# A change to a kernel

A Trainium2 kernel in raw Bass. Each change is traced through the code before it is run; then its result is given, and at the end why.

## The kernel

This version passes the check below. Parts that the changes do not touch are left out, as marked.

~~~python
from contextlib import ExitStack
import concourse.bass as bass
from concourse import mybir
P = 128
B, L, DM = 4, 1024, 512
DI, NST, DR, DC = 1024, 16, 32, 4
H, F, FS = 1024, 512, 1024
NE, TOPK, NG, TG = 32, 4, 4, 2
CAP = 2 * (2 * 512 * TOPK // NE)
NT = B * L
SCALE, EPS = 2.0, 1e-5
ET = DI // P
KD = DM // P
KH = H // P
TT = NT // P
ST = NE * CAP // P
TPE = CAP // P
HB = 512
NEWTON = 3
ROOT = 3 + 3 * NEWTON
CHOICE = 21
ROUTE = CHOICE + 5
DROPPED = 1 << 16
TB = 32
NC = L // TB
GN = 4
NH = NST // 2
# ... lines 28 to 33 stand in the diff
F32R = mybir.dt.float32r
I32 = mybir.dt.int32
U32 = mybir.dt.uint32
AX = mybir.AxisListType.X
def after(eng, sem, value):
    if isinstance(value, int):
        if value > 0:
            eng.wait_ge(sem, value)
    else:
        assert value.min_val > 0
        eng.wait_ge(sem, value)
def turns(eng, n, body, last=False, first=1):
    for i in range(first):
        body(i)
    with eng.Fori(first, n - last) as i:
# ... lines 49 to 54 stand in the diff
        ctx.callback(self.give_back)
    def give_back(self):
        self.nc.clear_and_free_semaphores(self)
        self.nc.all_engine_barrier()
    def __call__(self, name):
        self.append(self.nc.alloc_semaphore(name))
        return self[-1]
class Steps:
    def __init__(self, eng, sem, per):
        self.eng, self.sem, self.per, self.n, self.turn = eng, sem, per, 0, 0
    def start(self, turn):
        self.turn, self.n = turn, 0
    def resume(self, turn, n):
        self.turn, self.n = turn, n
    def end(self):
        assert self.n == self.per, (self.n, self.per)
    def then(self, ins, gate=None):
        ins.then_inc(self.sem, 1)
        self.n += 1
        self.eng.wait_ge(self.sem, self.turn * self.per + self.n)
        if gate is not None:
            self.eng.sem_inc(gate, 1)
def inverse_root(st, dve, y, var, tmp):
    st.then(dve.tensor_scalar(tmp[:, 0:1], var, EPS, None, ALU.add))
    st.then(dve.tensor_scalar(tmp[:, 1:2].bitcast(I32), tmp[:, 0:1].bitcast(I32), 1, None, ALU.arith_shift_right))
    st.then(dve.tensor_scalar(y.bitcast(I32), tmp[:, 1:2].bitcast(I32), -1.0, float(0x5F3759DF), ALU.mult, ALU.add))
    for _ in range(NEWTON):
        st.then(dve.scalar_tensor_tensor(out=tmp[:, 1:2], in0=y, scalar=y, in1=tmp[:, 0:1], op0=ALU.mult, op1=ALU.mult))
        st.then(dve.tensor_scalar(tmp[:, 1:2], tmp[:, 1:2], -0.5, 1.5, ALU.mult, ALU.add))
        st.then(dve.tensor_tensor(y, y, tmp[:, 1:2], ALU.mult))
def inverse_roots(st, dve, y, var, tmp):
    st.then(dve.tensor_scalar(tmp[:, 0, :], var, EPS, None, ALU.add))
    st.then(dve.tensor_scalar(tmp[:, 1, :].bitcast(I32), tmp[:, 0, :].bitcast(I32), 1, None, ALU.arith_shift_right))
    st.then(dve.tensor_scalar(y.bitcast(I32), tmp[:, 1, :].bitcast(I32), -1.0, float(0x5F3759DF), ALU.mult, ALU.add))
    for _ in range(NEWTON):
        st.then(dve.tensor_tensor(tmp[:, 1, :], y, y, ALU.mult))
        st.then(dve.tensor_tensor(tmp[:, 1, :], tmp[:, 1, :], tmp[:, 0, :], ALU.mult))
        st.then(dve.tensor_scalar(tmp[:, 1, :], tmp[:, 1, :], -0.5, 1.5, ALU.mult, ALU.add))
# ... lines 93 to 99 stand in the diff
        USILU, XP, DT, LOG, DUT = 1, 1, ET + 1, ET + 3, ET + 5
        def z_steps(g):
            if g < ET:
                a = 1 + 3 * (g // 2) + g % 2
                return (a, a), (a + 1, a + 1)
            a = 13 + (g - ET) * 5 // 2
            if a + 3 >= Q:
                return (a, a), (a + 1, a + 1)
            if a + 3 >= Q - 1:
                return (a, a), (a + 1, a + 2)
            return (a, a + 1), (a + 2, a + 3)
        counted = {ZG * g + i: (z_steps(g)[0][i], z_steps(g)[1][i]) for g in range(Q // ZG) for i in range(ZG)}
        z_counted = [[k for k in range(Q) if counted[k][0] == s] for s in range(Q)]
        z_gated = [[k for k in range(Q) if counted[k][1] == s] for s in range(Q)]
        assert sum(map(len, z_gated)) == Q
        w_in = arena[:, 0:KD * DI].rearrange("p (k e) -> p k e", k=KD)
        w_x = sb("w_x", [P, ET, 3, XR])
        w_dts = sb("w_dt_split", [P, DI], F32R)
        conv_w = sb("conv_w", [P, ET, DC])
        conv_b = sb("conv_b", [P, ET])
        dt_b = sb("dt_b", [P, ET])
        a_neg = sb("a_neg", [P, ET, NST + 1])
        ctxT = arena[:, KD * DI:3 * KD * DI].rearrange("p (b k l) -> p b k l", b=2, k=KD)
        u = sb("u", [P, UR, L])
        xd = sb("xd", [XR, L])
        xds = sb("xd_split", [P, L], F32R)
        ebuf = sb("ebuf", [P, SR, L])
# ... lines 127 to 133 left out
        zero = sb("zero1", [P, ROW])
# ... lines 135 to 138 left out
        psX = [ctx.enter_context(nc.psum_tensor(f"psX{i}", [P, L], F32)) for i in range(2)]
        psV = ctx.enter_context(nc.psum_tensor("psV", [P, L], F32))
        psD = ctx.enter_context(nc.psum_tensor("psD", [P, HB], F32))
        psN = ctx.enter_context(nc.psum_tensor("psN", [P, HB], F32))
# ... lines 143 to 169 left out
        s_dust = [[sem(f"p1_du_stored{i}_{place}") for place in range(2)] for i in range(2)]
# ... lines 171 to 195 left out
        block = ctx.enter_context(nc.Block())
# ... lines 197 to 205 left out
        def u_at(q, start=0, size=L):
            return u[:, q % UR, start:start + size]
# ... lines 208 to 227 left out
        def _(sp):
# ... lines 229 to 254 left out
            def store_b(b, part, twin):
# ... lines 256 to 259 left out
                for k in range(P // TB):
                    band = dr["bT"][b, part]
                    diagonal = bass.AP(band.tensor, band.offset + twin * BAND * ROW + k * ET * NH,
                                       [[SKEW, TB], [TB * SKEW, 2], [1, ET * NH]])
                    sp.dma_start(diagonal, f32(bT[k::P // TB, part]).rearrange("t h j n -> t h (j n)")).then_inc(s_btst, 16)
# ... lines 265 to 270 left out
            def store_du(q):
                for part, ready in ((0, s_duhi), (1, s_dulo)):
                    sp.wait_ge(ready, q + 1)
                    sp.dma_start(dr["duT"][q, part].rearrange("t (k j) e -> (t k) j e", j=ET), f32(duT[du_place(q)][:, part]))\
                        .then_inc(s_dust[part][du_place(q)] if q < Q - 1 else early["du_last"], 16)
            def clear_b(b):
                sp.wait_ge(s_zero, 1)
                bands = dr["bT"][b].rearrange("c h z -> (c h z)").rearrange("(p r z) -> p r z", p=P, z=ROW)
                sp.dma_start(bands, zero[:].unsqueeze(1).to_broadcast([P, bands.shape[1], ROW])).then_inc(s_btz, 16)
            def zero_matrix(piece):
                sp.wait_ge(s_psx, (B - 1) * ET)
                sp.wait_ge(s_zero, 1)
                rows = f32(m0[:]).rearrange("p (r z) -> p r z", z=ROW)[:, TB // 2 + 4 * piece:TB // 2 + 4 * piece + 4]
                sp.dma_start(rows, zero[:].unsqueeze(1).to_broadcast([P, 4, ROW])).then_inc(s_mz, 16)
            def first_matrix():
                sp.wait_ge(s_mz, 16 * 4)
                sp.wait_ge(s_mzp, 1)
                sp.wait_ge(s_btst, 4 * P // TB * 16)
                for dst_, src_ in matrix_blocks(f32(m0[:]).rearrange("p (t r) -> p t r", t=TB), dr, 0, 0):
                    sp.dma_start(dst_, src_).then_inc(early["m"], 16)
            def first_du(part):
# ... lines 292 to 294 left out
                for twin in range(2):
                    sp.dma_start(f32(taps[part * 2 * TB + twin:(part + 1) * 2 * TB:2]), dr["duT"][0, twin]).then_inc(early["du"], 16)
# ... lines 297 to 347 left out
            sp.wait_ge(s_btst, 4 * P // TB * 16 * B)
# ... lines 349 to 352 left out
            for stored in s_dust:
                for place in range(2):
                    sp.wait_ge(stored[place], 16 * sum(du_place(q) == place for q in range(Q - 1)))
# ... lines 356 to 463 left out
        def _(act):
# ... lines 465 to 478 left out
            def b_head(b):
# ... lines 480 to 483 left out
                after(act, s_btst, b * 4 * P // TB * 16)
# ... lines 485 to 580 left out
        def _(dve):
# ... lines 582 to 632 left out
            def du_rest(q):
                dve.wait_ge(s_duhi, q + 1)
                after(dve, s_dust[1][du_place(q)], du_before(q) * 16)
                place = duT[du_place(q)]
                dve.tensor_tensor(place[:, 1], du_bank(q), f32(place[:, 0]), ALU.subtract).then_inc(s_dulo, 1)
# ... lines 638 to 650 left out
            def b_rest(b):
                dve.wait_ge(s_bthi, b + 1)
                after(dve, s_btst, b * 4 * P // TB * 16)
# ... lines 654 to 685 left out
            du_rest(DRAINED)
            correction(LAST - 2)
            du_rest(DRAINED + 1)
            correction(LAST - 1)
            delta(LAST - 2)
            delta(LAST - 1)
            for q in range(LAST, Q):
                correction(q)
                delta(q)
                du_rest(q - LAG)
                if q == LAST + 1:
                    b_rest(B - 1)
            for q in range(Q - LAG, Q):
                du_rest(q)
        @block.gpsimd
        def _(pool):
            def step(s):
                on_tile(s, LOG, lambda q: delta_and_du(pool, q) if q < TAIL else None)
            steps(step)
            pool.wait_ge(s_psx, Q)
            pool.memset(f32(m0[:, 0:TB * ROW // 2]), 0.0).then_inc(s_mzp, 1)
def matrix_blocks(m, dr, b, half):
    for part in range(2):
        for a in range(TB // BAND):
            band = dr["bT"][b, part, half]
            rows = bass.AP(band.tensor, band.offset + a * BAND * SKEW, [[BAND * ROW, 2 * BAND], [1, BAND * ROW]])
            p0 = part * 2 * TB + a * 2 * BAND
            yield m[p0:p0 + 2 * BAND, a * BAND:(a + 1) * BAND].rearrange("p t r -> p (t r)"), rows
def selective_scan(nc, io, dr, ident, arena, m0, duT, early):
    with ExitStack() as ctx:
        sb = lambda name, shape, dt=F32: ctx.enter_context(nc.sbuf_tensor(name, shape, dt))
        sem = Semaphores(nc, ctx)
        NU = B * ET
        SETS = NU * NST
        PARTS = 4
        CP = NC // PARTS
        CH = CP // 2
        HR = 4
        AHEAD, BEHIND = 3, 6
# ... lines 725 to 733 stand in the diff
        dl = sb("dl", [P, 2, L])
        dbu = sb("dbu", [P, 2, GN, L])
        h = sb("h", [P, HR, L])
        aux = sb("aux", [P, ET, P])
        da = [ctx.enter_context(nc.psum_tensor(f"da{i}", [P, L], F32)) for i in range(2)]
        psb = ctx.enter_context(nc.psum_tensor("psb", [P, CP, TB, GN], F32))
        psy = ctx.enter_context(nc.psum_tensor("psy", [P, ET, P], F32))
        ut = aux[:].rearrange("p t c -> p (t c)")
        def product_bank(k):
            if k < GN and k % 2:
                return psy[:].rearrange("p e (q n) -> p (e q) n", n=GN).rearrange("p (c t) n -> p c t n", t=TB)
            return psb[:]
        s_c = sem("p2_constants")
        s_gate = sem("p2_gate")
        s_zero = sem("p2_matrix_zero")
        s_m = [sem(f"p2_matrix_loaded{half}") for half in range(2)]
        s_du = [sem(f"p2_du_loaded{r}") for r in range(PARTS)]
        s_cl = [sem(f"p2_c_loaded{n}") for n in range(NST)]
        s_ld = [sem(f"p2_delta_loaded{i}") for i in range(2)]
        s_ut = sem("p2_u_loaded")
        s_szl = sem("p2_silu_loaded")
        s_gst = sem("p2_gated_stored")
        s_mm = sem("p2_input_multiplied")
        s_ev = sem("p2_input_copied")
        s_da = sem("p2_decay")
        s_scan = sem("p2_state")
        s_hc = sem("p2_state_times_c")
# ... lines 761 to 763 left out
        s_gated = sem("p2_gated")
        block = ctx.enter_context(nc.Block())
# ... lines 766 to 771 left out
        def _(sp):
# ... lines 773 to 776 left out
            def load_du(i, r):
                after(sp, s_mm, 2 * ((i - 1) * NST + NST - PARTS + r + 1) if i else 0)
                for part in range(2):
                    for twin in range(2):
                        sp.dma_start(f32(duT[part * 2 * TB + twin:(part + 1) * 2 * TB:2, r * CP:(r + 1) * CP, :]),
                                     dr["duT"][i, twin][:, r * CP:(r + 1) * CP, :]).then_inc(s_du[r], 16)
            def load_m(b, half):
                if b:
                    sp.wait_ge(s_mm, 2 * ((b * ET - 1) * NST + (half + 1) * NH))
                else:
                    sp.wait_ge(s_zero, 1)
                for dst_, src_ in matrix_blocks(f32((m0, m1)[half]).rearrange("p (t r) -> p t r", t=TB), dr, b, half):
                    sp.dma_start(dst_, src_).then_inc(s_m[half], 16)
# ... lines 790 to 792 left out
            def load_u(i):
                if i == 0:
                    sp.wait_ge(early["du_last"], 32)
# ... lines 796 to 800 left out
            def store(i):
                sp.wait_ge(s_gated, i + 1)
                sp.dma_start(dr["gated"][i // ET].rearrange("(t p) (e c) -> e p t c", p=P, c=P)[i % ET], aux[:])\
                    .then_inc(s_gst if i < NU - 1 else early["gated"], 16)
            def first_weights():
                sp.wait_ge(s_mm, 2 * ((NU - 1) * NST + NH))
                for mat, src_ in enumerate((io["w_sg"], io["w_su"])):
                    for half in range(2):
                        w0 = (2 * mat + half) * KH * HB // 2
                        sp.dma_start(arena[:, w0:w0 + KH * HB // 2].rearrange("p (k f) -> p k f", k=KH // 2),
                                     src_[:, 0:HB].rearrange("(h k p) f -> h p k f", h=2, p=P)[half]).then_inc(early["w3"][mat][half], 16)
            def first_tokens():
                sp.wait_ge(s_mm, 2 * SETS)
                sp.wait_ge(s_gst, 16 * ET)
                for t in range(2):
                    for i, src_ in enumerate((dr["gated"], io["x"])):
                        w0 = 2 * KH * HB + (2 * i + t) * H
                        sp.dma_start(arena[:, w0:w0 + H], src_.rearrange("b (t p) h -> (b t) p h", p=P)[t]).then_inc(early["x"][t], 16)
            load_delta(0)
            for n in range(FIRST):
                load_c(0, n)
            load_u(0)
            load_m(0, 1)
            for n in range(FIRST, NST):
                load_c(0, n)
            for i in range(NU):
                b = (i + 1) // ET
                turn = i % ET == ET - 1 and b < B
                turned = i % ET == 0 and i
                final = i == NU - 1
# ... lines 831 to 839 stand in the diff
                    load_u(i)
                if turned:
                    for n in range(12, NST):
# ... lines 843 to 849 stand in the diff
                        load_du(i + 1, r)
                load_silu(i)
                if final:
# ... lines 853 to 859 stand in the diff
        def _(act):
            act.dma_start(gate[:], io["g_x"].partition_broadcast(P)).then_inc(s_c, 16)
            def copy_input(k):
                if k >= SETS:
                    return
                g, r = k // GN, k % GN
                after(act, s_scan, (g - 1) * GN)
                for half in range(2):
                    act.wait_ge(s_mm, 2 * k + half + 1)
                    c0 = r * CP + half * CH
                    act.activation(dbu[:, g % 2].rearrange("p n (t c) -> p n t c", c=NC)[:, :, :, c0:c0 + CH],
                                   product_bank(k)[:, half * CH:(half + 1) * CH].rearrange("p c t n -> p n t c"),
                                   ACT.Copy).then_inc(s_ev, 1)
            def unit(i, n, k):
                if n == 0:
                    act.wait_ge(s_ld[i % 2], (i // 2) * 32 + 32)
                after(act, s_scan, k - 1)
                act.activation(da[k % 2][:, :], dl[:, i % 2, :], ACT.Exp, scale=ad[:, i % 2, n:n + 1]).then_inc(s_da, 1)
                copy_input(k + AHEAD)
                if k == GATED_AT:
                    act.wait_ge(s_c, 16)
                    act.activation(gate[:], gate[:], ACT.Tanh).then_inc(s_gate, 1)
                if n == 2:
                    after(act, s_skip, i)
                    act.activation(skip[:], ident[:], ACT.Copy, scale=ad[:, i % 2, NST:NST + 1]).then_inc(s_sk, 1)
            for k in range(AHEAD):
                copy_input(k)
            units(unit)
        @block.vector
        def _(dve):
# ... lines 890 to 904 left out
            dve.wait_ge(early["du_last"], 32)
# ... lines 906 to 908 left out
        def _(pool):
            pool.memset(f32(m1), 0.0).then_inc(s_zero, 1)
# ... lines 911 to 917 left out
        def _(pe):
            def multiply_b(k):
                i, g, r = k // NST, (k % NST) // GN, k % GN
                if g == 0:
                    if i:
                        pe.wait_ge(s_du[r], i * 64)
                    elif r == 0:
                        pe.wait_ge(early["du"], 64)
                half = k % (ET * NST) // NH
                if k == 0:
                    pe.wait_ge(early["m"], 2 * TB // BAND * 16)
                elif k % (ET * NST) in (0, NH):
                    pe.wait_ge(s_m[half], (i // ET + half) * 2 * TB // BAND * 16)
                for half in range(2):
                    after(pe, s_ev, 2 * ((k - 1 if k <= GN else k) - 1) + half + 1)
                    for j in range(half * CH, (half + 1) * CH):
                        mm = pe.matmul(product_bank(k)[:, j], duT[:, r * CP + j, :], m[g // 2][:, :, r * CP + j, g % 2 * GN:(g % 2 + 1) * GN], start=True, stop=True)
                    mm.then_inc(s_mm, 1)
            def add_state(k):
                i, n = k // NST, k % NST
                if n == 0:
                    after(pe, s_gated, i)
                pe.wait_ge(s_hc, k + 1)
                for t in range(ET):
                    mm = pe.matmul(psy[:, t, :], h[:, k % HR, t * P:(t + 1) * P], ident[:], is_transpose=True,
                                   start=(n == 0 and t % 4 == 0), stop=(n == NST - 1 and t % 4 == 3))
                mm.then_inc(s_ys, 1)
                if n == SKIPPED:
                    pe.wait_ge(s_sk, i + 1)
                    pe.wait_ge(s_ut, i * 16 + 16)
                if 0 <= n - SKIPPED < ET // 2:
                    for t in (2 * (n - SKIPPED), 2 * (n - SKIPPED) + 1):
                        mm = pe.matmul(psy[:, t, :], ut[:, t * P:(t + 1) * P], skip[:], start=False, stop=False)
                    if n == SKIPPED + ET // 2 - 1:
                        mm.then_inc(s_skip, 1)
            for k in range(SETS + BEHIND):
                if k < SETS:
                    multiply_b(k)
                if k >= BEHIND:
                    add_state(k - BEHIND)
def shared_pass(nc, io, dr, part, slots, weights, ids, xg, ident, arena, early, wsp=None, xT=None, out=None):
# ... lines 959 to 965 stand in the diff
        EG = NE // NG
# ... lines 967 to 981 stand in the diff
            psX = ps("psXT", [P, 2, 4, P])
            xt = rest[:, 0:2 * H].rearrange("p (r h) -> p r h", r=2)
            xn = sb("xn", [P, 2, H])
            psR = ps("psR", [P, HB])
            tri = sb("tri", [P, P])
            ones = sb("ones", [P, P])
            iota = sb("iota", [P, NE])
            lower = sb("lower", [P, NG, NG])
            bias = sb("bias", [P, NE])
            gw = sb("gw", [P, KH, NE])
            gate2 = sb("gate_scaled", [P, 1])
            tok = sb("tok", [P, 2], I32)
            step = sb("token_step", [P, 1], I32)
            zero = sb("zero_table", [P, NE * CAP // P], I32)
            stats, mv, root, rstd = sb("stats", [P, 12]), sb("mv", [P, 2]), sb("root", [P, 2]), sb("rstd", [P, 1])
            th, scores, sc = sb("th", [P, NE]), sb("scores", [P, NE]), sb("sc", [P, NG, EG])
            gm, gs = sb("gm", [P, NG, 8]), sb("gs", [P, NG])
            gt, eq, rank = sb("gt", [P, NG, NG]), sb("eq", [P, NG, NG]), sb("rank", [P, NG])
            m8, i8, idx = sb("m8", [P, 8]), sb("i8", [P, 8], U32), sb("idx", [P, TOPK])
            oh, ow = sb("oh", [P, TOPK, NE]), sb("ow", [P, TOPK, NE])
            mask, run = sb("mask", [P, NE]), sb("run", [P, NE])
            w4, ws = sb("w4", [P, TOPK]), sb("ws", [P, 2])
            pos, over, sf = sb("pos", [P, TOPK]), sb("over", [P, TOPK]), sb("sf", [P, TOPK])
            si = sb("si", [P, 2, TOPK], I32)
            xTf = sb("xTf", [P, 2, KH, P])
            xin = rest[:, 2 * H:4 * H].rearrange("p (r h) -> p r h", r=2)
        else:
            y = raw.rearrange("p r (k h) -> p r k h", h=H)
            si = sb("si", [P, 2, TOPK], I32)
# ... lines 1011 to 1027 left out
        if route:
# ... lines 1029 to 1037 left out
            gated = dr["gated"].rearrange("b (t p) h -> (b t) p h", p=P)
# ... lines 1039 to 1043 left out
        block = ctx.enter_context(nc.Block())
# ... lines 1045 to 1054 left out
        def _(sp):
# ... lines 1056 to 1063 left out
            if route:
                sp.wait_ge(early["gated"], 16)
            def load(t, par):
                if route:
                    sp.dma_start(xt[:, par, :], gated[t]).then_inc(s_x[par], 16)
                    sp.dma_start(xin[:, par, :], x0[t]).then_inc(s_x[par], 16)
                else:
                    sp.dma_start(xT[:, par].bitcast(F32), dr["xT"][t]).then_inc(s_x[par], 16)
            def store_transposed(t, par):
                sp.wait_ge(s_xlo, 2 * t + 2)
                sp.dma_start(dr["xT"][t], xT[:, par].bitcast(F32)).then_inc(s_xtst[par], 16)
# ... lines 1075 to 1077 left out
            def store(t, par):
                sp.wait_ge(*((s_ac, t + 1) if route else (s_sum, t * SUMS + SUMS)))
                sp.dma_start(dr["acc"][t] if route else o[t], ac[:, par, :])\
                    .then_inc(early["acc"] if route and isinstance(t, int) and t == TT - 1 else s_acst[par], 16)
            cols = slice(0, HB)
            if route:
                for half in range(2):
                    sp.wait_ge(s_wlo, half + 1)
                    sp.dma_start(raw[:, 0, halves[half]].rearrange("p (k f) -> p k f", k=KF // 2),
# ... lines 1087 to 1090 left out
            def first_expert():
                sp.wait_ge(s_wlo, 6)
                for m, src in enumerate((io["w1"], io["w3"])):
                    for half in range(2):
                        sp.dma_start(raw[:, m, halves[half]].rearrange("p (k f) -> p k f", k=KH // 2),
                                     src[0].rearrange("(h k p) f -> h p k f", h=2, p=P)[half]).then_inc(early["w4"][m][half], 16)
# ... lines 1097 to 1122 left out
            def first_ids():
# ... lines 1124 to 1126 left out
                for r in range(2 * TPE):
                    sp.dma_start(ids[:, r:r + 1], tab[r]).then_inc(early["ids"][r], 16)
# ... lines 1129 to 1135 left out
        if route:
            @block.gpsimd
            def _(pool):
                def add_x(j, par):
                    if isinstance(j, int) and j == 0:
                        pool.wait_ge(early["x"][par], 32)
# ... lines 1142 to 1170 left out
                for t in range(TPE):
                    pool.wait_ge(early["ids"][t], 16)
                    pool.sem_inc(s_carry, 1)
                    pool.indirect_dma_start(xg[:, t, :], None, dr["xn"],
                                            bass.IndirectOffsetOnAxis(ap=ids[:, t:t + 1], axis=0),
                                            bounds_check=NT - 1, oob_is_err=False).then_inc(early["gat"][t], 16)
        else:
            @block.gpsimd
            def _(pool):
                pool.memset(y, 0.0).then_inc(s_zero, 1)
                pool.wait_ge(s_zero, 1)
                pool.wait_ge(early["ob"], 16)
# ... lines 1183 to 1195 left out
        def _(pe):
            def x_transpose(t, par):
                pe.wait_ge(s_xn, t + 1)
                after(pe, s_xlo, 2 * t)
                for k in range(KH):
# ... lines 1201 to 1209 left out
            def up(dst, m, par, done):
                product(dst[:], [[xT[:, par, c, k, :] for c in range(2)] for k in range(KH)],
                        [[wsp[:, m, c, k * HB:(k + 1) * HB] for c in range(2)] for k in range(KH)], done)
            def down(t):
                pe.wait_ge(s_hlo, t + 1)
                after(pe, s_ac if route else s_half, t)
                for hb in range(H // HB):
                    product(psO[:, hb * HB:(hb + 1) * HB], [[hT[:, c, k, :] for c in range(2)] for k in range(KF)],
                            [[wsp[:, 2, c, k * H + hb * HB:k * H + (hb + 1) * HB] for c in range(2)] for k in range(KF)],
                            s_d if hb else None)
            def logits(t, par):
                for k in range(KH):
                    mm = pe.matmul(psR[:, 0:NE], xTf[:, par, k, :], gw[:, k, :], start=(k == 0), stop=(k == KH - 1))
# ... lines 1223 to 1229 left out
            def pair(j):
                for par in range(2):
# ... lines 1232 to 1235 left out
                    else:
                        if known and t == 0:
                            pe.wait_ge(early["xT"], 16)
# ... lines 1239 to 1265 left out
            def h_transpose(t):
                pe.wait_ge(s_h, t + 1)
                after(pe, s_hlo, t)
                for k in range(KF):
# ... lines 1270 to 1277 left out
        def _(act):
# ... lines 1279 to 1282 left out
            def weight_head(m):
                for half in range(2):
                    act.wait_ge(early["w3"][m][half] if m < 2 else s_raw[half], 16)
                    act.activation(wsp[:, m, 0, halves[half]], raw[:, m % 2, halves[half]], ACT.Copy).then_inc(s_whi, 1)
            def x_head(t, par, j):
# ... lines 1288 to 1290 left out
                for hb in range(2):
                    ks = slice(4 * hb, 4 * hb + 4)
                    act.activation(xT[:, par, 0, ks, :], psX[:, hb], ACT.Copy).then_inc(s_xhi, 1)
# ... lines 1294 to 1301 left out
                    if not first:
                        h_head(t - 1)
                    act.wait_ge(s_g, t + 1)
                    after(act, s_htr, t)
                    act.activation(sg[:], psG[:], ACT.Silu).then_inc(s_sg, 1)
                    if route and not last:
                        x_head(t + 1, 1 - par, j + par)
                        logit_tanh(t + 1, False)
                    if route and last:
                        expert_head(0)
            def logit_tanh(t, first):
                act.wait_ge(s_lg, t + 1)
                if not first:
                    act.wait_ge(s_ch, (t - 1) * ROUTE + 1)
                    act.wait_ge(s_posr, t)
                act.activation(th[:], psR[:, 0:NE], ACT.Tanh, scale=0.5).then_inc(s_th, 1)
            def expert_head(m):
                act.wait_ge((s_g, s_u)[m], TT)
                for half in range(2):
                    act.wait_ge(early["w4"][m][half], 16)
                    act.activation(wsp[:, m, 0, halves[half]], raw[:, m, halves[half]], ACT.Copy).then_inc(s_whi, 1)
            def h_head(t):
                act.wait_ge(s_htr, t + 1)
                after(act, s_d, t)
                act.activation(hT[:, 0], psH[:], ACT.Copy).then_inc(s_hhi, 1)
            def scaled_out(t, j, par):
                act.wait_ge(s_d, t + 1)
                after(act, s_acst[par], j * 16)
# ... lines 1330 to 1335 stand in the diff
                weight_head(2)
            else:
                act.wait_ge(early["ob"], 16)
                gate_tanh()
            turns(act, TT // 2, pair, last=True, first=2)
            if route:
                scaled_out(TT - 2, TT // 2 - 1, 0)
            h_head(TT - 1)
            if route:
                expert_head(1)
                scaled_out(TT - 1, TT // 2 - 1, 1)
        @block.vector
        def _(dve):
            f32 = lambda ap: ap.bitcast(F32)
            def x_rest(t, par):
                for hb in range(2):
                    ks = slice(4 * hb, 4 * hb + 4)
                    dve.wait_ge(s_xhi, 4 * t + 2 * (hb + 1))
                    dve.tensor_tensor(xT[:, par, 1, ks, :], psX[:, hb], f32(xT[:, par, 0, ks, :]), ALU.subtract)\
                        .then_inc(s_xlo, 1)
            def h_rest(t):
                dve.wait_ge(s_hhi, t + 1)
                dve.tensor_tensor(hT[:, 1], psH[:], f32(hT[:, 0]), ALU.subtract).then_inc(s_hlo, 1)
            def multiply(t):
                dve.wait_ge(s_sg, t + 1)
                dve.wait_ge(s_u, t + 1)
                dve.tensor_tensor(sg[:], sg[:], psU[:], ALU.mult).then_inc(s_h, 1)
# ... lines 1363 to 1470 left out
                    dve.wait_ge(s_whi, 2 * m + half + 1)
                    dve.tensor_tensor(wsp[:, m, 1, halves[half]], raw[:, m % 2, halves[half]],
                                      f32(wsp[:, m, 0, halves[half]]), ALU.subtract).then_inc(s_wlo, 1)
            def expert_rest(m):
                for half in range(2):
                    dve.wait_ge(s_whi, 2 * (3 + m) + half + 1)
                    dve.tensor_tensor(wsp[:, m, 1, halves[half]], raw[:, m, halves[half]],
                                      f32(wsp[:, m, 0, halves[half]]), ALU.subtract).then_inc(s_wlo, 1)
            if route:
                norm(0, 0, 0)
                weight_rest(0)
                x_rest(0, 0)
                weight_rest(1)
                dve.wait_ge(s_c, 16 * NCONST)
                dve.wait_ge(s_init, 1)
                dve.wait_ge(s_tanh, 1)
                dve.tensor_scalar(gate2[:], gate[:], SCALE, None, ALU.mult)
                weight_rest(2)
            turns(dve, TT // 2, pair, last=True, first=2)
            if route:
                expert_rest(0)
            else:
                finish(TT - 2, TT // 2 - 1, 0)
            h_rest(TT - 1)
            if route:
                expert_rest(1)
            else:
# ... lines 1498 to 1512 stand in the diff
        psO = [ps(f"psO4{t}", [P, HB]) for t in range(2)]
        psT = [ps(f"psT4{t}", [P, 4, P]) for t in range(2)]
        s_raw = [[sem(f"p4_matrix_loaded{i}_half{half}") for half in range(2)] for i in range(2)]
        s_ids = [sem(f"p4_ids_loaded{i}") for i in range(IR)]
        s_gat = [sem(f"p4_rows_gathered{i}") for i in range(TPE)]
        s_obst = [sem(f"p4_rows_stored{i}") for i in range(TPE)]
        s_whi = sem("p4_matrix_heads")
        s_wlo = sem("p4_matrix_rests")
        s_tr = sem("p4_transposed")
        s_thi = sem("p4_transposed_heads")
        s_tlo = sem("p4_transposed_rests")
        s_g = sem("p4_gate_product")
        s_u = sem("p4_up_product")
        s_sg = sem("p4_silu")
        s_h = sem("p4_hidden")
        s_d = sem("p4_down_product")
        s_oa = sem("p4_out_first_half")
        s_ob = sem("p4_out_second_half")
        s_carry = sem("p4_pool_carry")
        block = ctx.enter_context(nc.Block())
        f32 = lambda ap: ap.bitcast(F32)
        ROUNDS = [("h", 0, 0), ("x", 0, 0), ("h", 1, 0), ("x", 0, 1), ("x", 1, 0), ("x", 1, 1)]
        H_DONE = (1, 3)
        X_DONE = (4, 6)
        halves = (slice(0, WN // 2), slice(WN // 2, WN))
        NR = len(ROUNDS)
        HEAD = 2 * TPE
# ... lines 1540 to 1544 left out
        def gathered(eng, e, t):
            if isinstance(e, int) and e == 0:
                eng.wait_ge(early["gat"][t], 16)
# ... lines 1548 to 1555 left out
        def _(sp):
            tab = dr["tab"].rearrange("(s p) o -> s p o", p=P)
            def load_ids(s, r):
                sp.dma_start(ids[:, r:r + 1], tab[s]).then_inc(s_ids[r], 16)
            def load_matrix(e, x, m):
# ... lines 1561 to 1566 left out
                for half in range(2):
                    after(sp, s_wlo, 2 * (3 * e + m - 2) + half + 1 - DONE)
                    sp.dma_start(raw[:, c, halves[half]].rearrange("p (k f) -> p k f", k=(KF if m == 2 else KH) // 2),
                                 src[half]).then_inc(s_raw[c][half], 16)
            def store_rows(e, t):
                sp.wait_ge(s_oa, TPE * e + t + 1)
                sp.wait_ge(s_ob, TPE * e + t + 1)
                sp.dma_start(dr["ob"].rearrange("(s p) h -> s p h", p=P)[TPE * e + t], ob[:, t, :])\
                    .then_inc(early["ob"] if t and isinstance(e, int) and e == NE - 1 else s_obst[t], 16)
            load_matrix(0, 0, 2)
            load_matrix(1, 1, 0)
            def expert(e, j, x):
# ... lines 1579 to 1581 left out
                if not (known and e + 2 >= NE):
                    for t in range(TPE):
                        gathered(sp, e, t)
                        load_ids(TPE * (e + 2) + t, (TPE * x + t) % IR)
# ... lines 1586 to 1589 left out
                if known and e == NE - 1:
                    sp.wait_ge(s_u, TPE * NE)
                    sp.dma_start(xT[:, 0].bitcast(F32), dr["xT"][0]).then_inc(early["xT"], 16)
# ... lines 1593 to 1598 left out
        def _(pool):
            def expert(e, j, x):
                if isinstance(e, int) and e == 0:
                    return
                for t in range(TPE):
                    if isinstance(e, int) and e < 2:
                        pool.wait_ge(early["ids"][(TPE * x + t) % IR], 16)
                        pool.wait_ge(s_tr, 2 * t + 2)
                    else:
                        pool.wait_ge(s_ids[(TPE * x + t) % IR], (e // 2) * 16)
                        pool.wait_ge(s_tr, HEAD + (e - 2) * NR + X_DONE[t])
                    pool.sem_inc(s_carry, 1)
                    r = (TPE * x + t) % IR
                    pool.indirect_dma_start(xg[:, t, :], None, dr["xn"],
                                            bass.IndirectOffsetOnAxis(ap=ids[:, r:r + 1], axis=0),
# ... lines 1614 to 1616 left out
        def _(pe):
            def transpose_round(kind, t, hb, n, bank, e):
                if kind == "h":
                    pe.wait_ge(s_h, TPE * e + t + 1)
# ... lines 1621 to 1641 left out
            def gate_up(e, x, m, t, ks=range(KH)):
                if ks[0] == 0:
                    after(pe, (s_sg, s_h)[m], TPE * (e - 1) + t + 1 if not (isinstance(e, int) and e == 0) else 0)
                product((psG, psU)[m][t][:], [[xT[:, t, part, k, :] for part in range(2)] for k in range(KH)],
                        [weights_of(x, m, k, 0) for k in range(KH)], (s_g, s_u)[m], ks,
                        2 * (3 * e + m) - DONE if t == 0 and not (isinstance(e, int) and e == 0) else None)
            def down(e, x, t, hb):
                after(pe, (s_oa, s_ob)[hb], TPE * e + t)
                product(psO[hb][:], [[hT[:, t, part, k, :] for part in range(2)] for k in range(KF)],
                        [weights_of(x, 2, k, hb * HB) for k in range(KF)], s_d, range(KF),
                        2 * (3 * e + 2) - DONE if t == 0 and hb == 0 else None)
            def expert(e, j, x):
# ... lines 1654 to 1658 left out
                for t in range(TPE):
# ... lines 1660 to 1662 left out
                gate_up(e, x, 1, 1, range(KH // 2))
                round_of("h", 0, 0)
                gate_up(e, x, 1, 1, range(KH // 2, KH))
# ... lines 1666 to 1679 left out
        def split(e, step, *which):
            for kind, t, hb, n, bank in rounds(e):
                if (kind, t, hb) == which:
                    step(kind, t, n, bank, hT[:, t] if kind == "h" else xT[:, t, :, 4 * hb:4 * hb + 4, :], e)
        @block.scalar
        def _(act):
            def head(kind, t, n, bank, dst, e):
# ... lines 1687 to 1689 left out
                elif e is not None:
                    act.wait_ge(s_u, TPE * e + t + 1)
                act.activation(dst[:, 0], psT[bank][:], ACT.Copy).then_inc(s_thi, 1)
            def matrix_head(e, x, m):
# ... lines 1694 to 1696 left out
                else:
                    after(act, (s_g, s_u)[m - 1], TPE * e if not (isinstance(e, int) and e < 1) else 0)
# ... lines 1699 to 1705 left out
            def silu(e, t):
                act.wait_ge(s_g, TPE * e + t + 1)
# ... lines 1708 to 1727 left out
            act.wait_ge(early["acc"], 16)
            for n in range(HEAD):
                head("x", n // 2, n, n % 2, xT[:, n // 2, :, 4 * (n % 2):4 * (n % 2) + 4, :], None)
            turns(act, NE // XT, four(expert), last=True)
        @block.vector
        def _(dve):
# ... lines 1734 to 1741 left out
            def multiply(e, t):
                dve.wait_ge(s_sg, TPE * e + t + 1)
                dve.wait_ge(s_u, TPE * e + t + 1)
# ... lines 1745 to 1770 left out
            for n in range(HEAD):
                rest("x", n // 2, n, n % 2, xT[:, n // 2, :, 4 * (n % 2):4 * (n % 2) + 4, :], None)
            turns(dve, NE // XT, four(expert), last=True)
def program(nc, io, out):
    assert FS == 2 * HB
    dt = lambda name, shape, t=F32: nc.dram_tensor(name, shape, t, kind="Internal").ap()
    dr = {k: dt("scratch_" + k, s) for k, s in dict(
        a=(ET, P, NST + 1), x1=(TT, P, H), gated=(B, L, H), u=(B * ET, P, L), dl=(B * ET, P, L), szT=(B * ET, P, ET, P),
        c=(B, NST, L), xn=(NT, H), acc=(TT, P, H), ob=(NE * CAP, H)).items()}
    dr["duT"] = dt("scratch_duT", (B * ET, 2, TB, NC, P))
    dr["bT"] = dt("scratch_bT", (B, 2, 2, TB * SKEW))
    dr["xT"] = dt("scratch_xT", (TT, P, 2, KH, P))
    dr["tab"] = dt("scratch_tab", (NE * CAP, 1), I32)
    WN = KH * HB
    with ExitStack() as ctx:
        sem = Semaphores(nc, ctx)
        ident = ctx.enter_context(nc.sbuf_tensor("ident", [P, P], F32))
        with nc.sbuf_tensor("m_first", [P, TB * ROW], F32R) as m0, nc.sbuf_tensor("du_taps", [P, NC, P], F32R) as taps:
            pass
        with nc.sbuf_tensor("raw_place", [P, 2 * WN], F32), nc.sbuf_tensor("xT_place", [P, 2, 2, KH, P], F32R) as xT:
            pass
        arena = ctx.enter_context(nc.sbuf_tensor("arena", [P, 2 * WN + 4 * H], F32))[:]
        early = dict(m=sem("early_matrix"), du=sem("early_du"), x=[sem(f"early_tokens{i}") for i in range(2)],
                     w3=[[sem(f"early_shared{i}_half{half}") for half in range(2)] for i in range(2)],
                     w4=[[sem(f"early_expert{i}_half{half}") for half in range(2)] for i in range(2)], xT=sem("early_transposed"),
                     ids=[sem(f"early_ids{i}") for i in range(2 * TPE)], gat=[sem(f"early_rows{i}") for i in range(TPE)],
                     du_last=sem("last_du_stored"), gated=sem("last_gated_stored"), acc=sem("last_acc_stored"),
                     ob=sem("last_rows_stored"))
        mamba_inputs(nc, io, dr, ident, arena, m0, taps, early)
# ... lines 1800 to 1806 stand in the diff
        fourth = ctx.enter_context(nc.sbuf_tensor("wsp_fourth", [P, 2, WN], F32R))
        experts(nc, io, dr, ids, xg, ident, arena, early, [wsp[:, 0], wsp[:, 1], wsp[:, 2], fourth[:]], xT)
        shared_pass(nc, io, dr, 1, slots, weights, ids, xg, ident, arena, early, wsp, xT, out)
def kernel(x, ctx_1024, g_xattn, g_ffn, L0_xattn_in_proj_w, L0_xattn_conv_w, L0_xattn_conv_b, L0_xattn_x_proj_w,
           L0_xattn_dt_proj_w, L0_xattn_dt_proj_b, L0_xattn_A_log, L0_xattn_D, L0_ffn_gate_w, L0_ffn_gate_bias,
           L0_ffn_w1, L0_ffn_w2, L0_ffn_w3, L0_ffn_shared_gate, L0_ffn_shared_up, L0_ffn_shared_down):
    import numpy as np
    import concourse.bacc as bacc
    from concourse.bass_utils import run_bass_kernel_spmd
    per_tile = lambda v: np.ascontiguousarray(np.asarray(v).reshape(-1, P).T)
    t = lambda v: np.ascontiguousarray(np.asarray(v).T)
    arrays = dict(
        x=np.asarray(x), ctxT=np.ascontiguousarray(np.asarray(ctx_1024).transpose(0, 2, 1)),
        w_in=t(L0_xattn_in_proj_w), w_x=t(L0_xattn_x_proj_w), w_dt=t(L0_xattn_dt_proj_w),
        conv_w=np.asarray(L0_xattn_conv_w), conv_b=per_tile(L0_xattn_conv_b), dt_b=per_tile(L0_xattn_dt_proj_b),
        a_log_d=np.concatenate([np.asarray(L0_xattn_A_log), np.asarray(L0_xattn_D)[:, None]], 1), g_x=np.asarray(g_xattn), g_f=np.asarray(g_ffn),
        ident=np.eye(P, dtype=np.float32), tri=np.triu(np.ones((P, P), np.float32), 1),
        iota=np.arange(NE, dtype=np.float32), lower=np.tril(np.ones((NG, NG), np.float32), -1).reshape(-1),
        tok=(np.arange(P)[:, None] + P * np.arange(2)[None, :]).astype(np.int32), gate_w=t(L0_ffn_gate_w),
        gate_b=np.asarray(L0_ffn_gate_bias), w1=np.asarray(L0_ffn_w1), w2=np.asarray(L0_ffn_w2), w3=np.asarray(L0_ffn_w3),
        w_sg=np.asarray(L0_ffn_shared_gate), w_su=np.asarray(L0_ffn_shared_up), w_sd=np.asarray(L0_ffn_shared_down))
    nc = bacc.Bacc("TRN2", target_bir_lowering=False, num_devices=1)
    io = {k: nc.dram_tensor("in_" + k, a.shape, mybir.dt.from_np(a.dtype), kind="ExternalInput").ap()
          for k, a in arrays.items()}
    out = nc.dram_tensor("out", (B, L, H), F32, kind="ExternalOutput").ap()
    program(nc, io, out)
    r = run_bass_kernel_spmd(nc, [{"in_" + k: a for k, a in arrays.items()}], core_ids=[0])
    return r.results[0]["out"]
~~~

## The check

Each version is built for the chip and then run in the instruction-level simulator with its race detector on. The run must end, and the outputs must be finite and agree with the reference within bounds. A version can fail by a data race, a semaphore race, a deadlock, NaN or inf, wrong values, a read of memory that it has not written, or a refusal by the build. The simulator fills memory that was never written with NaN and refuses most reads of bytes that still belong to an earlier tile.

## Change 1, to the kernel above

~~~diff
--- before.py
+++ after.py
@@ -28,6 +28,7 @@
 BAND = 8
 ROW = NC * NH
 SKEW = 2 * BAND * ROW + ROW
+LINE = 64
 ALU = mybir.AluOpType
 ACT = mybir.ActivationFunctionType
 F32 = mybir.dt.float32
@@ -49,6 +50,16 @@
         body(i)
     if last:
         body(n - 1)
+def places(nc, ctx, named=lambda name: name):
+    def place(name, shape, dt=F32):
+        size = 4
+        for n in shape[1:]:
+            size *= n
+        tensor = ctx.enter_context(nc.sbuf_tensor(named(name), shape, dt))
+        if -(-size * 2 // LINE) % 2:
+            ctx.enter_context(nc.sbuf_tensor(named(name + "_pad"), [P, LINE // 8], F32))
+        return tensor
+    return place
 class Semaphores(list):
     def __init__(self, nc, ctx):
         self.nc = nc
@@ -93,7 +104,7 @@
         st.then(dve.tensor_tensor(y, y, tmp[:, 1, :], ALU.mult))
 def mamba_inputs(nc, io, dr, ident, arena, m0, taps, early):
     with ExitStack() as ctx:
-        sb = lambda name, shape, dt=F32: ctx.enter_context(nc.sbuf_tensor(name, shape, dt))
+        sb = places(nc, ctx)
         sem = Semaphores(nc, ctx)
         Q, SR, ZG, ZR, UR = B * ET, 4, 2, 4, 15
         XR = DR + 2 * NST
@@ -725,9 +736,9 @@
         GATED, SKIPPED = 1, 6
         GATED_AT = 8
         FIRST = 5
+        m0, m1 = m0[:], sb("m", [P, TB * ROW], F32R)[:]
         skip = sb("skip", [P, P])
         gate = sb("gate2", [P, 1])
-        m0, m1 = m0[:], sb("m", [P, TB * ROW], F32R)[:]
         m = [v.rearrange("p (t c n) -> p t c n", t=TB, c=NC) for v in (m0, m1)]
         c = sb("c", [P, NST, L])
         ad = sb("ad", [P, 2, NST + 1])
@@ -831,9 +842,7 @@
                 if not final:
                     load_delta(i + 1)
                 if turned:
-                    load_m(b, 1)
-                if turned:
-                    for n in range(8, 12):
+                    for n in range(10, 12):
                         load_c(b, n)
                 if i:
                     store(i - 1)
@@ -843,7 +852,7 @@
                         load_c(b, n)
                 if turn:
                     load_m(b, 0)
-                    for n in range(2):
+                    for n in range(4):
                         load_c(b, n)
                 for r in range(PARTS):
                     if not final:
@@ -853,7 +862,8 @@
                     first_weights()
                     first_tokens()
                 if turn:
-                    for n in range(2, 8):
+                    load_m(b, 1)
+                    for n in range(4, 10):
                         load_c(b, n)
             store(NU - 1)
         @block.scalar
@@ -959,7 +969,7 @@
     route = part == 0
     with ExitStack() as ctx:
         nm = lambda name: f"{name}_s{part}"
-        sb = lambda name, shape, dt=F32: ctx.enter_context(nc.sbuf_tensor(nm(name), shape, dt))
+        sb = places(nc, ctx, nm)
         ps = lambda name, shape: ctx.enter_context(nc.psum_tensor(nm(name), shape, F32))
         named = Semaphores(nc, ctx)
         sem = lambda name: named(nm(name))
@@ -967,15 +977,15 @@
         KF = HB // P
         WN = KH * HB
         raw = arena[:, 0:2 * WN].rearrange("p (r w) -> p r w", r=2)
+        if route:
+            xT = sb("xT", [P, 2, 2, KH, P], F32R)
+        hT = sb("hT", [P, 2, KF, P], F32R)
         gate = sb("gate", [P, 1])
         rest = arena[:, 2 * WN:2 * WN + 4 * H]
-        if route:
-            xT = sb("xT", [P, 2, 2, KH, P], F32R)
         ac = sb("ac", [P, 2, H])
         if not route:
             x1t = xg
         sg = sb("sg", [P, HB])
-        hT = sb("hT", [P, 2, KF, P], F32R)
         psG, psU = ps("psG", [P, HB]), ps("psU", [P, HB])
         psO, psH = ps("psO", [P, H]), ps("psH", [P, KF, P])
         if route:
@@ -1330,6 +1340,7 @@
                 act.activation(ac[:, par, :], psO[:], ACT.Copy, scale=gate[:, 0:1]).then_inc(s_ac, 1)
             if route:
                 weight_head(0)
+                act.wait_ge(early["gated"], 16)
                 x_head(0, 0, 0)
                 weight_head(1)
                 gate_tanh()
@@ -1498,15 +1509,15 @@
                 finish(TT - 1, TT // 2 - 1, 1)
 def experts(nc, io, dr, ids, xg, ident, arena, early, wsp, xT):
     with ExitStack() as ctx:
-        sb = lambda name, shape, dt=F32: ctx.enter_context(nc.sbuf_tensor(name, shape, dt))
+        sb = places(nc, ctx)
         ps = lambda name, shape: ctx.enter_context(nc.psum_tensor(name, shape, F32))
         sem = Semaphores(nc, ctx)
         KF = F // P
         WN = KH * F
         IR, WR, XT = 4, 4, 4
         raw = arena[:, 0:2 * WN].rearrange("p (r w) -> p r w", r=2)
+        hT = sb("hT4", [P, TPE, 2, KF, P], F32R)
         sg = sb("sg4", [P, TPE, F])
-        hT = sb("hT4", [P, TPE, 2, KF, P], F32R)
         ob = sb("ob", [P, TPE, H])
         psG = [ps(f"psG4{t}", [P, F]) for t in range(TPE)]
         psU = [ps(f"psU4{t}", [P, F]) for t in range(TPE)]
@@ -1800,7 +1811,7 @@
         selective_scan(nc, io, dr, ident, arena, m0, taps, early)
         slots = ctx.enter_context(nc.sbuf_tensor("slots", [P, TT * TOPK], I32))
         weights = ctx.enter_context(nc.sbuf_tensor("weights", [P, TT * TOPK], F32))
-        ids = ctx.enter_context(nc.sbuf_tensor("ids", [P, 2 * TPE], I32))
+        ids = ctx.enter_context(nc.sbuf_tensor("ids", [P, 2 * P], I32))
         xg = ctx.enter_context(nc.sbuf_tensor("xg", [P, TPE, H], F32))
         wsp = ctx.enter_context(nc.sbuf_tensor("wsp", [P, 3, 2, WN], F32R))
         shared_pass(nc, io, dr, 0, slots, weights, ids, xg, ident, arena, early, wsp)
~~~

### Trace

1. Hunks in order.
 - `LINE = 64`, a new constant.
 - `places`: allocates a tensor, plus a 32-byte pad when its size is an odd number of 32-byte units.
 - `mamba_inputs`: `sb` becomes `places`, so addresses of that phase move up.
 - `selective_scan`: `m1` is allocated before `skip` and `gate`; its `sb` lambda stays.
 - Scan loads: `load_m(b, 1)` moves from the `turned` trip to the end of the `turn` trip. `load_c` groups become 0-3, 4-9, 10-11, 12-15 (before: 0-1, 2-7, 8-11, 12-15).
 - `shared_pass`: `places` with `nm`; `xT` and `hT` come first; ACT gains `act.wait_ge(early["gated"], 16)`.
 - `experts`: `places`; `hT` before `sg`.
 - `program`: `ids` grows from 16 to 1024 bytes a partition.

2. `places`. For `conv_b` [128, 8]: size 32, `-(-64 // 64)` = 1, odd, pad [P, 8] F32 = 32 bytes. For `stats` [128, 12]: 48 bytes, 96/64 rounds up to 2, no pad; a 32-byte granule gives 64. Every dtype passed is 4 bytes wide, which matches `size = 4`. Pad names carry the tensor's name through `named`, so they are distinct. Nothing reads a pad, so its NaN is harmless.

3. Mamba addresses. `w_x` 6144, `w_dts` 4096, `conv_w` 128, `conv_b` 32+32, `dt_b` 32+32, `a_neg` 544+32: `u` moves up 96 bytes. Later tensors stand partly in left-out lines, so no total can be formed; growth is a few pads. The last du store may outlive this phase. Can the scan overwrite its source? `load_u(0)` waits `early["du_last"]` at 32, and DVE has the same wait before its work. The source only shifts upward, inside `h` and towards `aux`, the DVE-written and `load_u`-written buffers. No printed line shows a new overlap.

4. Scan addresses. Base is 512 + 49152 = 49664. Before, `skip` 512, `gate` 32, then `m1` 32768; now `m1`, `skip`, `gate`. The sum is 33312 either way, so `c` and all after it stay. The unwaited writes at the start into these bytes are Pool's `memset(f32(m1))` and ACT's DMA into `gate`. Both stay inside the same 33312 bytes. These are mamba's weights and the first places of `u`, whose engine reads end at the barrier in `give_back`. The waits on any `u` stores are in left-out lines, and the byte range is one that was already written early.

5. SP order at a turn, i = 7, b = 1, k0 = 112. `load_delta(8)`, `store(6)`, `load_u(7)`, then `load_m(1,0)` waits s_mm 2*(7*16+8) = 240. `load_c(1,0..3)` follows, whose wait is left out; it must await the last use of c[n] by tile 7. Does holding SP until state 3 of tile 7 starve anything? State k0+3 needs `h[k%4]` freed by add_state(k0-1), which PE issues after multiply k0+5. That needs only du and m of tile 7, already loaded. So the wait is met without `load_du(8, r)`, which comes next.

6. `load_du(8, 3)` waits 2*(7*16+16) = 256. The moved `load_m(1,1)` waits s_mm 2*(7*16+16) = 256, the same count, so it adds no new stall there. This count means PE has finished every read of `m1` in tile 7: the last matmul of each half carries `then_inc(s_mm, 1)`, and matmuls complete in program order. The overwrite is therefore ordered.

7. `load_c(1,4..9)` then needs states up to k0+9. State k0+9 needs add_state(k0+5), issued after multiply k0+11: in tile 7. PE at SKIPPED = 6 waits `s_ut`, loaded by `load_u(7)` earlier in this trip. Neither the next `load_delta(9)` nor `store(7)` is needed for that. Even multiply k0+16, in front of add_state(k0+10), needs only m0 and du of tile 8, already issued. No cycle forms.

8. Trip i = 8: b = 9//8 = 1, `turned`, loads 10 and 11, then 12-15. Each n is loaded exactly once for b = 1, as at i = 15/16 and 23/24. At i = 31, b = 4 is not < B, so nothing loads. For s_m[1], `load_m(0,1)` gives 8 DMAs × 16 = 128 and PE waits (0+1)*128; `load_m(1,1)` makes 256, waited at (1+1)*128. The second batch is issued only after PE has passed the first wait, so the counts cannot mix.

9. Route pass in bytes. ident and arena 49664, slots and weights 1024, `ids` 1024, `xg` 8192, `wsp` 98304: 158208. `xT` 16384, `hT` 4096, `gate` 64, `ac` 8192, `sg` 2048, `xn` 8192: 197184. `tri`, `ones` 1024; `iota`, `lower`, `bias`, `gw` 1344; three 64s; `zero` 256; four 64s of statistics: 200256. `th`, `scores`, `sc` 384; `gm` and four 64s 384; three 64s; `oh`, `ow` 1024; `mask`, `run` 256; `w4`, `ws`, `pos`, `over`, `sf`, `si` 384: 202880. `xTf` 8192 ends at 211072. The SBUF page gives 224 − 16, about 208 KiB usable; about 1,700 bytes remain on the printed allocations.

10. Is the last gated store still reading `aux`? In the scan: 49664 + 33312 + 65536 + 160 + 8192 + 32768 + 16384 = 206016, so `aux` is 206016–210112. `xTf` is 202880–211072. Its parity 0 half, 202880–206976, now overlaps `aux`; before it lay near 201312–205408 and did not. Token tile 0 arrives by `early["x"]`, so it does not imply that store. The writer: DVE waits `s_xhi` at `4 * t + 2 * (hb + 1)`, two increments per hb, while the printed loop line shows one ACT copy. The second ACT copy must be the left-out `xTf` one, since `x_rest` prints no `xTf` write. The new `act.wait_ge(early["gated"], 16)` precedes `x_head(0, 0, 0)` and closes it. No other listed route buffer reaches 206016.

11. Can that wait hang? `store(NU - 1)` increments `early["gated"]` by 16 and was issued in the scan; the semaphore belongs to `program`, so it is not cleared by the scan. SP also waits for it. It completes on its own.

12. Experts. `fourth` 158208–190976, `hT4` to 199168, `sg4` to 203264, `ob` to 211456: fits. The last acc store reads `ac[1]` at 182848–186944, inside `fourth`. `act.wait_ge(early["acc"], 16)` comes before any ACT head, and DVE rests follow heads. `ids` columns 0-3 keep the same slices; indirect offsets use one column, so width 256 changes only the row pitch.

13. Shared pass 1 starts at 190976: `hT` to 195072, `gate` 64, `ac` to 203328, `sg` to 205376, `si` to 205440. The late ob store reads `ob[:,1]` at 207360–211456, so no overlap on the printed allocations; ACT and Pool also wait `early["ob"]`.

14. Weighing. The loads keep their waits and counts, the sums fit, and nothing was found to fail. The riskiest new access is ACT's write of `xTf` parity 0 over `aux`, closed by the added wait on `early["gated"]`. Residual doubt lies in mamba's unseen sizes and its last du store. The forecast is a pass.

Verdict before the run: it passes the check (chance of passing: 83 in 100).

### Result

The version passed the check. It also gave the right result on a Trainium2 chip.

## Why change 1 passed

A near version failed with a data race:

~~~text
RaceCondition: Single-core race (core 0)
WRITE(xTf_s0) without proper synchronization with prior op READ(aux) that updates last_gated_stored to 16, but this WRITE only waited on last_gated_stored >= 0. The prior op is SDMA packets on HWDGE queue of SP (qSPDynamicHW) engines 0,1,2,3,4,5,6,7,8,9,10,11,12,13,14,15 (#1081 on engine 0).
Prior Instruction I-5290 :  SP DMACopy wait:S[p2_gated]>=32 out=[dt.float32@scratch_gated_set+3146624:[[1024, 128], [131072, 8], [1, 128]]] in=[dt.float32@aux_set:[[1024, 128], [128, 8], [1, 128]]] queue=qSPDynamicHW mode=Copy oob_is_err=True cce_op=AluOpType.bypass single_packet=False ant_dge_precooked=True  update:S[last_gated_stored]+=16
[cut]
~~~

From that version to this one:

~~~diff
--- before.py
+++ after.py
@@ -725,5 +725,5 @@
 def selective_scan(nc, io, dr, ident, arena, m0, duT, early):
     with ExitStack() as ctx:
-        sb = places(nc, ctx)
+        sb = lambda name, shape, dt=F32: ctx.enter_context(nc.sbuf_tensor(name, shape, dt))
         sem = Semaphores(nc, ctx)
         NU = B * ET
@@ -1341,4 +1341,5 @@
             if route:
                 weight_head(0)
+                act.wait_ge(early["gated"], 16)
                 x_head(0, 0, 0)
                 weight_head(1)
~~~

The last scan store, `store(NU - 1)`, may still be reading `aux` when `shared_pass` part 0 begins: it increments `early["gated"]`, which lives in `program`, so nothing at the end of the scan waits for it. On the printed allocations `aux` occupies bytes 206016–210112. The larger `ids` (+992 bytes) and 576 bytes of pads in front of `xTf` move its parity 0 half from 201312–205408 to 202880–206976, so it now reaches into `aux`. Parity 0 is filled at the start of the pass, and token tile 0 arrives through `early["x"]`, which does not cover the last store. SP's own `sp.wait_ge(early["gated"], 16)` does not hold back this write.

ACT's added wait before `x_head(0, 0, 0)` keeps it right. The near version lacked it. Its other differing line, `places` in the scan, adds two 32-byte pads and puts `aux` at 206080–210176, still under the parity 0 half, so that line does not decide the fault. The message names exactly this pair: WRITE(`xTf_s0`) against READ(`aux`), by the store waiting on `p2_gated` >= 32, the last of NU = 32, with `last_gated_stored` waited only to 0. The rule, from the DMA page and the message: a DMA has finished with its bytes once its full semaphore count has arrived; a lower count does not show that. That ACT performs the `xTf` write is likely; the line is left out and the shown message names no engine for that write.

The trace in hindsight. The forecast was right. Step 10 decided it: it laid out `aux` and `xTf` in bytes, found the new overlap, saw that `early["x"]` does not cover the last store, and closed it with the added ACT wait. Step 10 inferred from `s_xhi` counts that the left-out ACT copy writes `xTf`; the near message confirms the buffer but not the engine. Steps 3, 4, 5, 9 and 13 lean on left-out lines for mamba's later tensors, the waits on any `u` stores, `load_c`'s wait, or further allocations. The pass settles these for the simulator, mamba's last du store among them; the separate chip run gave the right result.

To carry over. When a change enlarges or pads buffers, recompute which new buffer now lies over the source of a DMA store left in flight across a phase boundary. Check that the engine that first writes those bytes is ordered after that store's full semaphore count, since a wait on another engine does it only if the writer is in turn ordered after that engine.
